# A change to a kernel

A Trainium2 kernel in raw Bass. Each change is traced through the code before it is run; then its result is given, and at the end why.

## The inputs

From the reference program:

~~~python
kernel_name = 'mk_adj_preln_d2_adj_r2_13f6dd'
~~~

The reference program's inputs, by name, type and shape:

~~~text
x: float32 [2048, 512]
adj: float32 [2048, 2048]
L0_gnn_adj_scaling_factor: float32 []
L0_gnn_weight: float32 [512, 512]
L0_gnn_wgt_alpha: float32 []
L0_gnn_act_alpha: float32 []
L0_gnn_act_alpha2: float32 []
~~~

## The kernel

This version passes the check below. Parts that the changes do not touch are left out, as marked.

~~~python
import numpy as np
import concourse.bass as bass
from concourse import mybir
from contextlib import ExitStack
P = 128
N = 2048
D = 512
T = N // P
KD = D // P
W = N // 2
B = W // P
UNITS = 2 * T
PAIR = 2 * N
RING = 6
EARLY = 6
ACT_LEVELS = 2 ** 4 - 1
WGT_LEVELS = 2 ** 3 - 1
SA = 256.0
SG = 256.0
SZ = 32.0
GROUPS = (0, 2, 6, 10, T)
LATE_GROUPS = (0, 13, 15, T)
MAGIC = 1.5 * 2.0 ** 23
EPS = 1e-5
ACT_COPIES = 4
def gnn_kernel(nc, x, adj, adj_scale, weight, wgt_alpha, act_alpha, act_alpha2, out):
    f32, f16 = mybir.dt.float32, mybir.dt.float16
    ALU, ACT = mybir.AluOpType, mybir.ActivationFunctionType
    ds = bass.ds
    ctx = ExitStack()
    with ctx:
        def sb(name, cols, dt=f32):
            return ctx.enter_context(nc.sbuf_tensor(name, [P, cols], dt))
        def pb(name, cols, dt=f32):
            return ctx.enter_context(nc.psum_tensor(name, [P, cols], dt))
        def sem(name):
            return ctx.enter_context(nc.semaphore(name))
        at = sb("at", T * PAIR, f16)
        feat = sb("feat", T * D)
# ... lines 40 to 45 left out
        tmp = sb("tmp", 2 * D)
# ... lines 47 to 49 left out
        mean_of = sb("mean_of", P)
# ... lines 51 to 57 left out
        mv3 = mv[:, :].rearrange("p (t two) -> p t two", two=2)
        pause = sb("pause", 1)
# ... lines 60 to 62 left out
        nt2 = sb("nt2", 2 * T)
        rowsum = sb("rowsum", UNITS)
        mask = sb("mask", T)
        rd = sb("rd", T)
        shift = sb("shift", T)
        cz = sb("cz", T)
        wstat = sb("wstat", 4)
        def late(tile, off, cols, dt):
            v = at[:, tile * PAIR + off:tile * PAIR + off + cols * (2 if dt == f32 else 1)]
            return v.bitcast(f32) if dt == f32 else v
        acc = late(15, 0, N, f32)
        w_raw = late(14, 0, KD * D, f32)
        w_int = late(13, 0, KD * D, f16)
        hq = [late(13, 2048 + 1024 * k, 2 * D, f16) for k in range(2)]
        xq = [late(12, 2048 * k, 2 * D, f32) for k in range(2)]
        sq = [late(11, 2048 * k, 2 * D, f32) for k in range(2)]
        hT = [late(10, 1024 * k, 2 * D, f16) for k in range(2)]
        ps_a = pb("ps_a", 2 * D)
        ps_b = pb("ps_b", 2 * D)
        ps_p = pb("ps_p", 2 * D)
        ps_h = pb("ps_h", D)
        ps_m = pb("ps_m", D)
        BANK = [ps_a[:, 0:D], ps_a[:, D:2 * D], ps_b[:, 0:D], ps_b[:, D:2 * D], ps_h[:, :], ps_m[:, :],
                ps_p[:, 0:D], ps_p[:, D:2 * D]]
        def turn_bank(u):
            return ps_a if u < EARLY or u % 2 == 0 else ps_b
        def turn_before(u):
            return u if u <= EARLY else u - 1
        hT_ps_bank = [ps_h[:, :].bitcast(f16), ps_m[:, :].bitcast(f16)]
        def sup_bank(t):
            return ps_b[:, (t % 2) * D:(t % 2 + 1) * D]
        def l0_bank(r):
            return ps_p[:, (r % 2) * D:(r % 2 + 1) * D]
        scal_in = sem("scal_in")
        w_in = [sem("w_in0"), sem("w_in1")]
        x_in = [sem(f"x_in{n}") for n in range(T // 2)]
        a_arr = [sem(f"a_arr{k}") for k in range(RING)]
        s_arr = [sem(f"s_arr{k}") for k in range(4)]
        x1_stored = [sem(f"x1_stored{t}") for t in range(T)]
        x1_back = [sem(f"x1_back{k}") for k in range(4)]
        out_stored = sem("out_stored")
        consts = sem("consts")
        chain = sem("chain")
# ... lines 106 to 122 left out
        sup_clamped = sem("sup_clamped")
        sq_ready = sem("sq_ready")
        turned = sem("turned")
        rs_done = sem("rs_done")
        athi = sem("athi")
        atlo = sem("atlo")
        acc_done = sem("acc_done")
        col_ps = sem("col_ps")
        prod_done = sem("prod_done")
        x1_ready = sem("x1_ready")
        gt_ready = sem("gt_ready")
        ghi = sem("ghi")
        g_ready = sem("g_ready")
        sum_ready = sem("sum_ready")
        shi = sem("shi")
        slo = sem("slo")
        half_used = sem("half_used")
        z_ps = sem("z_ps")
        zhi = sem("zhi")
# ... lines 142 to 144 left out
        block = ctx.enter_context(nc.Block())
        x_tiles = x.rearrange("(t p) d -> p t d", p=P)
        out_tiles = out.rearrange("(t p) d -> p t d", p=P)
        feat3 = feat[:, :].rearrange("p (t d) -> p t d", d=D)
        at4 = at[:, :].rearrange("p (r two i) -> p r two i", two=2, i=N)
        def unit_in(u):
            k = u % RING
            return a_in[:, k * W:(k + 1) * W] if k < 4 else splitf[:, (k - 4) * W:(k - 3) * W]
        SLOT = (2, 3, 0, 1)
        def sum_in(v):
            k = SLOT[v % 4]
            return a_in[:, k * W:(k + 1) * W]
        def used(v):
            return v - v // T + 1
        def part(k, lo):
            return split[:, (2 * k + lo) * W:(2 * k + lo + 1) * W]
        def at_half(r, lo, h):
            return at[:, r * PAIR + lo * N + h * W:r * PAIR + lo * N + (h + 1) * W]
        def at_block(r, lo, j):
            return at[:, ds(r * PAIR + lo * N + j * P, P)]
        def at_across(h, lo, j):
            return at4[:, B * h:B * (h + 1), lo, j * P:(j + 1) * P]
        def g_part(t, lo):
            return featp[:, ds(t * 2 * D + lo * D, D)]
        def z_part(j, lo):
            if j < B:
                return small[:, (2 * j + lo) * D:(2 * j + lo + 1) * D]
            return zp[:, (2 * (j - B) + lo) * D:(2 * (j - B) + lo + 1) * D]
        def arrivals(u):
            return 16 * (u // RING + 1)
        @block.sync
        def _(sp):
            for h in range(2):
                sp.dma_start(w_raw[:, 2 * h * D:2 * (h + 1) * D].rearrange("p (k d) -> p k d", d=D),
                             weight.rearrange("(k p) d -> p k d", p=P)[:, 2 * h:2 * h + 2, :]).then_inc(w_in[h], 16)
            for n in range(T // 2):
                sp.dma_start(feat3[:, 2 * n:2 * n + 2, :], x_tiles[:, 2 * n:2 * n + 2, :]).then_inc(x_in[n], 16)
            def rows(u):
                sp.dma_start(unit_in(u), adj[(u // 2) * P:(u // 2 + 1) * P, (u % 2) * W:(u % 2 + 1) * W])\
                  .then_inc(a_arr[u % RING], 16)
            def rows_again(u):
                sp.wait_ge(turned, u - RING + 1)
                sp.wait_ge(rs_done, u - RING + 1)
                sp.wait_ge(acc_done, u - RING + 1)
                rows(u)
            def store_x1(t):
                sp.wait_ge(x1_ready, t + 1)
                sp.dma_start(out_tiles[:, t:t + 1, :], feat3[:, t:t + 1, :]).then_inc(x1_stored[t], 16)
            def sums(v):
                h, j = v // T, v % T
                sp.dma_start(sum_in(v), adj[j * P:(j + 1) * P, h * W:(h + 1) * W]).then_inc(s_arr[v % 4], 16)
            def first_sums(v, last_user):
                sp.wait_ge(turned, last_user + 1)
                sp.wait_ge(rs_done, last_user + 1)
                sp.wait_ge(acc_done, last_user + 1)
                sums(v)
            for u in range(RING):
                rows(u)
            for u in range(RING, 2 * RING):
                rows_again(u)
            for r in range(10):
                rows_again(2 * r + 2 * RING)
                rows_again(2 * r + 2 * RING + 1)
                store_x1(r)
            first_sums(0, 26)
            first_sums(1, 27)
            store_x1(10)
            store_x1(11)
            first_sums(2, 30)
            first_sums(3, 31)
            store_x1(12)
            for v in range(4, UNITS):
                if v in (4, 5, 6):
                    store_x1(v + 9)
                sp.wait_ge(slo, v - 3)
                sums(v)
            sp.wait_ge(z_ps, 2 * B)
            for k in range(4):
                for t in range(4 * k, 4 * k + 4):
                    sp.wait_ge(x1_stored[t], 16)
                sp.dma_start(feat3[:, 4 * k:4 * k + 4, :], out_tiles[:, 4 * k:4 * k + 4, :]).then_inc(x1_back[k], 16)
            for t in range(T):
                sp.wait_ge(y_out, t + 1)
                sp.dma_start(out_tiles[:, t:t + 1, :], feat3[:, t:t + 1, :]).then_inc(out_stored, 16)
            sp.wait_ge(out_stored, 16 * T)
        @block.gpsimd
        def _(pool):
            nc.gpsimd.memset(mean_of[:, :], 1.0 / P).then_inc(consts, 1)
            nc.gpsimd.memset(ident32[:, :], 0.0).then_inc(consts, 1)
            pool.wait_ge(consts, 2)
            nc.gpsimd.affine_select(out=ident32[:, :], in_=ident32[:, :], compare_op=ALU.not_equal, fill=1.0,
                                    base=0, pattern=[[-1, P]], channel_multiplier=1).then_inc(consts, 1)
            pool.wait_ge(consts, 3)
            nc.gpsimd.tensor_copy(ident[:, :], ident32[:, :]).then_inc(consts, 1)
            def rows_out(n):
                pool.wait_ge(xq_ready, n + 1)
                if n >= 2:
                    pool.wait_ge(hT_ps, n - 1)
                nc.gpsimd.tensor_scalar(hq[n % 2], xq[n % 2], -MAGIC, 1.0, ALU.add, ALU.mult).then_inc(hq_ready, 1)
            def support_out(m):
                pool.wait_ge(sup_clamped, m + 1)
                nc.gpsimd.tensor_scalar(small[:, 2 * m * D:2 * (m + 1) * D], sq[m % 2], -MAGIC, 1.0,
                                        ALU.add, ALU.mult).then_inc(sq_ready, 1)
            def accumulate(u):
                half = acc[:, (u % 2) * W:(u % 2 + 1) * W]
                pool.wait_ge(a_arr[u % RING], arrivals(u))
                if u < 2:
                    nc.gpsimd.tensor_scalar(half, unit_in(u), 0.0, 1.0, ALU.add, ALU.mult).then_inc(acc_done, 1)
                else:
                    pool.wait_ge(acc_done, u - 1)
                    nc.gpsimd.tensor_tensor(half, half, unit_in(u), ALU.add).then_inc(acc_done, 1)
            for n in range(T // 2):
                rows_out(n)
                if n >= 3:
                    support_out(n - 3)
            for m in range(T // 2 - 3, T // 2):
                support_out(m)
            for u in range(UNITS):
                accumulate(u)
        @block.scalar
        def _(act):
            for n, v in enumerate((adj_scale, wgt_alpha, act_alpha, act_alpha2)):
                act.dma_start(scal[:, n:n + 1], v.partition_broadcast(P)).then_inc(scal_in, 16)
            def root(n, a, b):
                act.wait_ge(var_ready, n)
                nc.scalar.activation(nt1[:, a:b], var[:, a:b], ACT.Sqrt).then_inc(sd_ready, 1)
            def row_sum(u):
                act.wait_ge(a_arr[u % RING], arrivals(u))
                if u:
                    act.wait_ge(rs_done, u)
                nc.scalar.activation(junk, unit_in(u), ACT.Copy, accum_out=rowsum[:, u:u + 1]).then_inc(rs_done, 1)
            def hi_turned(u):
                act.wait_ge(turned, u + 1)
                nc.scalar.activation(at_half(u // 2, 0, u % 2), turn_bank(u)[:, :], ACT.Copy, scale=SA)\
                  .then_inc(athi, 1)
            def normalise(n):
                if 2 * n in GROUPS:
                    act.wait_ge(shift_ready, GROUPS.index(2 * n) + 1)
                if n >= 2:
                    act.wait_ge(hq_ready, n - 1)
                for t in (2 * n, 2 * n + 1):
                    last = nc.scalar.activation(xq[n % 2][:, (t % 2) * D:(t % 2 + 1) * D], feat[:, t * D:(t + 1) * D],
                                                ACT.Relu, bias=shift[:, t:t + 1], scale=rd[:, t:t + 1])
                last.then_inc(xn_ready, 1)
            def copy_transposes(m):
                act.wait_ge(hT_ps, m + 1)
                if m >= 2:
                    act.wait_ge(sup_ps, 2 * (m - 1))
                nc.scalar.activation(hT[m % 2], hT_ps_bank[m % 2], ACT.Copy).then_inc(hT_ready, 1)
            def scale_support(m):
                for t in (2 * m, 2 * m + 1):
                    act.wait_ge(sup_ps, t + 1)
                    if m >= 2:
                        act.wait_ge(sq_ready, m - 1)
                    nc.scalar.activation(sq[m % 2][:, (t % 2) * D:(t % 2 + 1) * D], sup_bank(t), ACT.Identity,
                                         bias=pos_magic, scale=c_sup).then_inc(sup_out, 1)
            def group_root(g):
                root(g + 1, GROUPS[g] + (g > 0), GROUPS[g + 1] + 1)
# ... lines 303 to 332 left out
            normalise(7)
            hi_turned(4)
            scale_support(5)
            hi_turned(5)
            scale_support(6)
            scale_support(7)
            for u in range(EARLY):
                row_sum(u)
            for u in range(EARLY, UNITS):
                row_sum(u)
                if u == UNITS - 2:
                    act.wait_ge(col_ps, 1)
                hi_turned(u)
            def late_root(g):
                root(5 + g, 0 if g == 0 else T + LATE_GROUPS[g], T + LATE_GROUPS[g + 1])
            def g_hi(t):
                act.wait_ge(x1_stored[t], 16)
                act.wait_ge(gt_ready, t + 1)
                nc.scalar.activation(g_part(t, 0), tmp[:, (t % 2) * D:(t % 2 + 1) * D], ACT.Relu).then_inc(ghi, 1)
            def sum_hi(v):
                act.wait_ge(sum_ready, v + 1)
                if v >= 2 and (v - 2) % T == T - 1:
                    act.wait_ge(z_ps, B * ((v - 2) // T + 1))
                elif v >= 2:
                    act.wait_ge(half_used, used(v - 2))
                nc.scalar.activation(part(v % 2, 0), sum_in(v), ACT.Copy).then_inc(shi, 1)
            def z_hi(t):
                act.wait_ge(z_ps, t + 1)
                nc.scalar.activation(z_part(t, 0), BANK[t % B], ACT.Copy, scale=cz[:, t:t + 1]).then_inc(zhi, 1)
            late_root(0)
            act.wait_ge(acc_done, UNITS)
            sum_hi(0)
            g_hi(0)
            sum_hi(1)
            g_hi(1)
            g_hi(2)
            late_root(1)
            for v in range(2, T):
                sum_hi(v)
                if v + 1 < T:
                    g_hi(v + 1)
                if v == 2:
                    late_root(2)
            sum_hi(T)
            sum_hi(T + 1)
            for t in range(B):
                z_hi(t)
            for v in range(T + 2, UNITS):
                sum_hi(v)
# ... lines 382 to 384 left out
        def _(dve):
            count = [0]
            def link(ins, fill=None):
                ins.then_inc(chain, 1)
                count[0] += 1
                if fill:
                    fill()
                dve.wait_ge(chain, count[0])
            def newton(n, a, b, fill=()):
                fill = list(fill) + [None] * (5 - len(fill))
                s = (lambda t: t[:, a:b])
                dve.wait_ge(sd_ready, n)
                link(nc.vector.reciprocal(s(inv), s(nt1)), fill[0])
                link(nc.vector.tensor_tensor(s(nt2), s(inv), s(inv), ALU.mult), fill[1])
                link(nc.vector.tensor_tensor(s(nt2), s(nt2), s(var), ALU.mult), fill[2])
                link(nc.vector.tensor_scalar(s(nt2), s(nt2), -0.5, 1.5, ALU.mult, ALU.add), fill[3])
                link(nc.vector.tensor_tensor(s(inv), s(inv), s(nt2), ALU.mult), fill[4])
            nc.vector.memset(pos_magic, MAGIC).then_inc(magic_set, 1)
            def stats(t):
                return st[:, 24 + 6 * (t % 4):30 + 6 * (t % 4)]
            def bn(t):
                if t % 2 == 0:
                    dve.wait_ge(x_in[t // 2], 16)
                return nc.vector.bn_stats(stats(t), feat[:, t * D:(t + 1) * D])
            def aggr(n, fill=None):
                for t in (2 * n, 2 * n + 1):
                    last = nc.vector.bn_aggr(mv[:, 2 * t:2 * t + 2], stats(t))
                link(last, fill)
            def group_var(a, b):
                nc.vector.tensor_scalar(var[:, a + 1:b + 1], mv3[:, a:b, 1], EPS, None, ALU.add).then_inc(var_ready, 1)
            def group_scale(n, a, b, fill=()):
                skip = 1 if a else 0
                newton(n, a + skip, b + 1, fill[:5])
                link(nc.vector.tensor_scalar(rd[:, a:b], inv[:, a + 1:b + 1], c_act, None, ALU.mult),
                     fill[5] if len(fill) > 5 else None)
                nc.vector.scalar_tensor_tensor(shift[:, a:b], mv3[:, a:b, 0], -1.0, rd[:, a:b],
                                               ALU.mult, ALU.mult).then_inc(shift_ready, 1)
            def quantise(n):
                dve.wait_ge(xn_ready, n + 1)
                nc.vector.tensor_scalar(xq[n % 2], xq[n % 2], float(ACT_LEVELS), MAGIC, ALU.min, ALU.add)\
                  .then_inc(xq_ready, 1)
            def copy_transposes(m):
                dve.wait_ge(hT_ps, m + 1)
                dve.wait_ge(sup_ps, 2 * (m - 1))
                nc.vector.tensor_copy(hT[m % 2], hT_ps_bank[m % 2]).then_inc(hT_moved, 1)
            def clip_support(m):
                dve.wait_ge(sup_out, 2 * m + 2)
                nc.vector.tensor_scalar(sq[m % 2], sq[m % 2], MAGIC, MAGIC + ACT_LEVELS, ALU.max, ALU.min)\
                  .then_inc(sup_clamped, 1)
            def round_weights(h):
                half = w_raw[:, 2 * h * D:2 * (h + 1) * D]
                dve.wait_ge(w_scaled, h + 1)
                return nc.vector.tensor_scalar(half, half, MAGIC, MAGIC + WGT_LEVELS, ALU.add, ALU.min)
            def weights_out(h):
                nc.vector.tensor_scalar(w_int[:, 2 * h * D:2 * (h + 1) * D], w_raw[:, 2 * h * D:2 * (h + 1) * D],
                                        MAGIC - WGT_LEVELS, -MAGIC, ALU.max, ALU.add).then_inc(w_ready, 1)
            def lo_turned(u):
                dve.wait_ge(athi, u + 1)
                nc.vector.scalar_tensor_tensor(at_half(u // 2, 1, u % 2), turn_bank(u)[:, :], SA,
                                               at_half(u // 2, 0, u % 2), ALU.mult, ALU.subtract).then_inc(atlo, 1)
            for k in range(KD):
                if k % 2 == 0:
                    dve.wait_ge(w_in[k // 2], 16)
                last = nc.vector.bn_stats(st[:, 6 * k:6 * k + 6], w_raw[:, k * D:(k + 1) * D])
            link(last)
            nc.vector.bn_aggr(wstat[:, 0:2], st[:, 0:6 * KD]).then_inc(wst_ready, 1)
            bn(0)
            dve.wait_ge(wst_ready, 1)
            dve.wait_ge(wst_ps, 1)
            link(nc.vector.tensor_tensor(wstat[:, 2:3], wstat[:, 0:1], ps_m[:, 0:1], ALU.subtract))
            nc.vector.scalar_tensor_tensor(wstat[:, 3:4], wstat[:, 2:3], wstat[:, 2:3], wstat[:, 1:2],
                                           ALU.mult, ALU.add).then_inc(wst_ready, 1)
            link(bn(1))
            aggr(0)
            dve.wait_ge(wst_ps, 2)
            nc.vector.tensor_scalar(var[:, 0:1], ps_m[:, 1:2], float(D * D) / float(D * D - 1), None, ALU.mult)
            group_var(GROUPS[0], GROUPS[1])
            dve.wait_ge(scal_in, 64)
            link(nc.vector.reciprocal(rec[:, :], scal[:, :]), lambda: bn(2))
            def scales():
                nc.vector.tensor_scalar(c_act, rec[:, 2:3], float(ACT_LEVELS), None, ALU.mult)
                nc.vector.tensor_scalar(c_sup, scal[:, 2:3], scal[:, 1:2], 1.0 / WGT_LEVELS, ALU.mult, ALU.mult)
                nc.vector.tensor_scalar(c_out, rec[:, 0:1], scal[:, 0:1], scal[:, 3:4], ALU.mult, ALU.mult)
            def more_scales():
                nc.vector.tensor_scalar(c_sup, c_sup, rec[:, 3:4], None, ALU.mult)
                nc.vector.tensor_scalar(c_out, c_out, 1.0 / (ACT_LEVELS * SA), None, ALU.mult)
            def weights_scale():
                nc.vector.tensor_scalar(c_wgt, inv[:, 0:1], rec[:, 1:2], float(WGT_LEVELS), ALU.mult, ALU.mult)
# ... lines 473 to 514 left out
            clip_support(7)
            def x1_tile(r):
                dve.wait_ge(prod_done, r + 1)
                xr = feat[:, r * D:(r + 1) * D]
                nc.vector.scalar_tensor_tensor(xr, l0_bank(r), c_out, xr, ALU.mult, ALU.add).then_inc(x1_ready, 1)
                dve.wait_ge(x1_ready, r + 1)
                link(nc.vector.bn_stats(stats(r), xr))
                nc.vector.bn_aggr(mv[:, 2 * r:2 * r + 2], stats(r))
            for r in range(12):
                lo_turned(2 * r + EARLY)
                x1_tile(r)
                lo_turned(2 * r + EARLY + 1)
            def late_var(g):
                a, b = LATE_GROUPS[g], LATE_GROUPS[g + 1]
                link(nc.vector.memset(pause[:, :], 0.0))
                nc.vector.tensor_scalar(var[:, T + a:T + b], mv3[:, a:b, 1], EPS, None, ALU.add).then_inc(var_ready, 1)
            def late_scale(g):
                a, b = LATE_GROUPS[g], LATE_GROUPS[g + 1]
                newton(5 + g, 0 if g == 0 else T + a, T + b)
                if g == 0:
                    link(nc.vector.tensor_tensor(inv[:, 0:T], inv[:, 0:T], mask[:, :], ALU.mult))
                    nc.vector.tensor_scalar(cz[:, :], inv[:, 0:T], 0.5 * SZ / (SA * SG), None, ALU.mult)
                link(nc.vector.scalar_tensor_tensor(rd[:, a:b], inv[:, T + a:T + b], SG, inv[:, a:b],
                                                    ALU.mult, ALU.mult))
            x1_tile(12)
            lo_turned(30)
            lo_turned(31)
            rs3 = rowsum[:, :].rearrange("p (t two) -> p t two", two=2)
            dve.wait_ge(rs_done, UNITS)
            dve.wait_ge(col_ps, 1)
            link(nc.vector.tensor_tensor(nt2[:, 0:T], rs3[:, :, 0], rs3[:, :, 1], ALU.add))
            link(nc.vector.tensor_scalar(nt2[:, 0:T], nt2[:, 0:T], 0.5, 1.0, ALU.mult, ALU.add))
            link(nc.vector.scalar_tensor_tensor(nt2[:, 0:T], ps_m[:, 0:T], 0.5 * P, nt2[:, 0:T],
                                                ALU.mult, ALU.add))
            link(nc.vector.tensor_scalar(mask[:, :], nt2[:, 0:T], 0.0, None, ALU.is_gt))
            nc.vector.tensor_scalar(var[:, 0:T], nt2[:, 0:T], 1e-30, None, ALU.max)
            late_var(0)
            late_scale(0)
            def g_tile(t):
                if t >= 2:
                    dve.wait_ge(g_ready, t - 1)
                nc.vector.tensor_scalar(tmp[:, (t % 2) * D:(t % 2 + 1) * D], feat[:, t * D:(t + 1) * D],
                                        mv3[:, t, 0:1], rd[:, t:t + 1], ALU.subtract, ALU.mult).then_inc(gt_ready, 1)
            def g_low(t):
                dve.wait_ge(ghi, t + 1)
                nc.vector.scalar_tensor_tensor(g_part(t, 1), tmp[:, (t % 2) * D:(t % 2 + 1) * D], 0.0, g_part(t, 0),
                                               ALU.max, ALU.subtract).then_inc(g_ready, 1)
            def sum_unit(v):
                h, j = v // T, v % T
                u = sum_in(v)
                u3 = u.rearrange("p (t i) -> p t i", i=P)
                dve.wait_ge(s_arr[v % 4], 16 * (v // 4 + 1))
                link(nc.vector.scalar_tensor_tensor(u3, u3, SA, at_across(h, 0, j), ALU.mult, ALU.add))
                last = nc.vector.tensor_tensor(u3, u3, at_across(h, 1, j), ALU.add)
                if j // B == h:
                    link(last)
                    diag = u[:, (j % B) * P:(j % B + 1) * P]
                    last = nc.vector.scalar_tensor_tensor(diag, ident[:, :], 2 * SA, diag, ALU.mult, ALU.add)
                last.then_inc(sum_ready, 1)
            def sum_lo(v):
                dve.wait_ge(shi, v + 1)
                nc.vector.tensor_tensor(part(v % 2, 1), sum_in(v), part(v % 2, 0), ALU.subtract).then_inc(slo, 1)
            def z_lo(t):
                dve.wait_ge(zhi, t + 1)
                nc.vector.scalar_tensor_tensor(z_part(t, 1), BANK[t % B], cz[:, t:t + 1], z_part(t, 0),
                                               ALU.mult, ALU.subtract).then_inc(z_ready, 1)
            sum_unit(0)
            g_tile(0)
            sum_lo(0)
            g_low(0)
            sum_unit(1)
            x1_tile(13)
            g_tile(1)
            sum_lo(1)
            g_low(1)
            sum_unit(2)
            g_tile(2)
            x1_tile(14)
            late_var(1)
            g_low(2)
            g_tile(3)
            x1_tile(15)
            late_var(2)
            sum_lo(2)
            g_low(3)
            late_scale(1)
            sum_unit(3)
            g_tile(4)
            sum_lo(3)
            g_low(4)
            late_scale(2)
            for v in range(4, T):
                sum_unit(v)
                if v + 1 < T:
                    g_tile(v + 1)
                sum_lo(v)
                if v + 1 < T:
                    g_low(v + 1)
            sum_unit(T)
            sum_unit(T + 1)
            sum_lo(T)
# ... lines 616 to 625 left out
            for t in range(T):
                dve.wait_ge(y_done, t + 1)
                dve.wait_ge(x1_back[t // 4], 16)
                xr = feat[:, t * D:(t + 1) * D]
                nc.vector.scalar_tensor_tensor(xr, BANK[t % 2], 1.0 / (SA * SZ), xr, ALU.mult, ALU.add)\
                  .then_inc(y_out, 1)
        @block.tensor
        def _(pe):
# ... lines 634 to 638 left out
            def keep_warm(products):
                for _ in range(products):
                    nc.tensor.matmul(ps_p[:, D:D + P], mean_of[:, :], mean_of[:, :], start=True, stop=True)
            def wait_copied(m):
                if m < ACT_COPIES:
                    pe.wait_ge(hT_ready, m + 1)
                else:
                    pe.wait_ge(hT_moved, m - ACT_COPIES + 1)
            def support(m):
                wait_copied(m)
                for t in (2 * m, 2 * m + 1):
                    if t >= 2:
                        pe.wait_ge(sup_out, t - 1)
                    for k in range(KD):
                        last = nc.tensor.matmul(sup_bank(t), hT[m % 2][:, ((t % 2) * KD + k) * P:((t % 2) * KD + k + 1) * P],
                                                w_int[:, k * D:(k + 1) * D], start=(k == 0), stop=(k == KD - 1))
                    last.then_inc(sup_ps, 1)
            def transpose_rows(n):
                pe.wait_ge(hq_ready, n + 1)
                if n == 1:
                    pe.wait_ge(c_wgt_ready, 1)
                if n >= 2:
                    wait_copied(n - 2)
                for k in range(2 * KD):
                    last = nc.tensor.transpose(hT_ps_bank[n % 2][:, k * P:(k + 1) * P], hq[n % 2][:, k * P:(k + 1) * P],
                                               ident[:, :])
                last.then_inc(hT_ps, 1)
            def turn(u):
                pe.wait_ge(a_arr[u % RING], arrivals(u))
                if turn_before(u):
                    pe.wait_ge(atlo, turn_before(u))
                if u == EARLY + 1:
                    pe.wait_ge(sup_out, T)
                for k in range(B):
                    last = nc.tensor.transpose(turn_bank(u)[:, k * P:(k + 1) * P], unit_in(u)[:, k * P:(k + 1) * P],
                                               ident32[:, :])
                last.then_inc(turned, 1)
            def layer0(r, js):
                if js[0] == 0:
                    if r >= 2:
                        pe.wait_ge(x1_ready, r - 1)
                    pe.wait_ge(atlo, 2 * r + 2)
                for j in js:
                    if r == 0 and j % 2 == 0:
                        pe.wait_ge(sq_ready, j // 2 + 1)
                    for lo in range(2):
                        last = nc.tensor.matmul(l0_bank(r), at_block(r, lo, j), small[:, j * D:(j + 1) * D],
                                                start=(j == 0 and lo == 0), stop=(j == T - 1 and lo == 1))
                if js[-1] == T - 1:
                    last.then_inc(prod_done, 1)
            keep_warm(26)
            transpose_rows(0)
            keep_warm(8)
            pe.wait_ge(w_ready, 2)
            support(0)
            transpose_rows(1)
# ... lines 695 to 726 left out
            turn(EARLY + 1)
            layer0(1, list(range(B, T)))
            for r in range(2, 14):
                turn(2 * r + EARLY - 2)
                layer0(r, list(range(B)))
                turn(2 * r + EARLY - 1)
                if r == 13:
                    pe.wait_ge(acc_done, UNITS)
                    for k in range(T):
                        last = nc.tensor.matmul(ps_m[:, k:k + 1], acc[:, k * P:(k + 1) * P], mean_of[:, 0:1],
                                                start=True, stop=True)
                    last.then_inc(col_ps, 1)
                layer0(r, list(range(B, T)))
            layer0(14, list(range(T)))
            layer0(15, list(range(T)))
            def second(h, first, k, j, v):
                pe.wait_ge(slo, v + 1)
                if h == 0:
                    pe.wait_ge(g_ready, j + 1)
                for t in range(B):
                    if first:
                        if h == 0:
                            if t == 0:
                                pe.wait_ge(atlo, UNITS)
                            if t >= 6:
                                pe.wait_ge(x1_ready, t + 9)
                        else:
                            pe.wait_ge(z_ready, t + 1)
                    for lo, g_lo in ((0, 0), (0, 1), (1, 0)):
                        last = nc.tensor.matmul(BANK[t], part(k, lo)[:, t * P:(t + 1) * P], g_part(j, g_lo),
                                                start=(first and lo + g_lo == 0), stop=False)
                last.then_inc(half_used, 1)
            def second_last(h, k, j, v):
                pe.wait_ge(slo, v + 1)
                if h == 0:
                    pe.wait_ge(g_ready, j + 1)
                for t in range(B):
                    for lo, g_lo in ((0, 0), (0, 1), (1, 0)):
                        last = nc.tensor.matmul(BANK[t], part(k, lo)[:, t * P:(t + 1) * P], g_part(j, g_lo),
                                                start=False, stop=(lo == 1))
                    last.then_inc(z_ps, 1)
            def sweep(h):
                v = T * h
                second(h, True, 0, 0, v)
                second(h, False, 1, 1, v + 1)
                with pe.Fori(1, T // 2 - 1) as c:
                    for k in range(2):
                        second(h, False, k, 2 * c + k, v + 2 * c + k)
                second(h, False, 0, T - 2, v + T - 2)
                second_last(h, 1, T - 1, v + T - 1)
# ... lines 777 to 796 left out
_INS = ["x", "adj", "L0_gnn_adj_scaling_factor", "L0_gnn_weight", "L0_gnn_wgt_alpha", "L0_gnn_act_alpha",
        "L0_gnn_act_alpha2"]
def kernel(**inputs):
# ... lines 800 to 803 left out
    for name in _INS:
# ... lines 805 to 808 left out
        args.append(nc.dram_tensor(f"in_{name}", a.shape, mybir.dt.from_np(a.dtype), kind="ExternalInput").ap())
    args.append(nc.dram_tensor("out_0", (N, D), mybir.dt.float32, kind="ExternalOutput").ap())
# ... lines 811 to 814 left out
~~~

## The check

Each version is built for the chip and then run in the instruction-level simulator with its race detector on. The run must end, and the outputs must be finite and agree with the reference within bounds. A version can fail by a data race, a semaphore race, a deadlock, NaN or inf, wrong values, a read of memory that it has not written, or a refusal by the build. The simulator fills memory that was never written with NaN and refuses most reads of bytes that still belong to an earlier tile.

## Change 1, to the kernel above

~~~diff
--- before.py
+++ after.py
@@ -13,6 +13,7 @@
 PAIR = 2 * N
 RING = 6
 EARLY = 6
+AHEAD = 14
 ACT_LEVELS = 2 ** 4 - 1
 WGT_LEVELS = 2 ** 3 - 1
 SA = 256.0
@@ -25,7 +26,7 @@
 ACT_COPIES = 4
 def gnn_kernel(nc, x, adj, adj_scale, weight, wgt_alpha, act_alpha, act_alpha2, out):
     f32, f16 = mybir.dt.float32, mybir.dt.float16
-    ALU, ACT = mybir.AluOpType, mybir.ActivationFunctionType
+    ALU, ACT, AXIS = mybir.AluOpType, mybir.ActivationFunctionType, mybir.AxisListType
     ds = bass.ds
     ctx = ExitStack()
     with ctx:
@@ -67,10 +68,12 @@
         shift = sb("shift", T)
         cz = sb("cz", T)
         wstat = sb("wstat", 4)
+        colp = sb("colp", UNITS * B)
+        late_shift = sb("late_shift", T)
+        cols = sb("cols", T)
         def late(tile, off, cols, dt):
             v = at[:, tile * PAIR + off:tile * PAIR + off + cols * (2 if dt == f32 else 1)]
             return v.bitcast(f32) if dt == f32 else v
-        acc = late(15, 0, N, f32)
         w_raw = late(14, 0, KD * D, f32)
         w_int = late(13, 0, KD * D, f16)
         hq = [late(13, 2048 + 1024 * k, 2 * D, f16) for k in range(2)]
@@ -92,11 +95,13 @@
         def sup_bank(t):
             return ps_b[:, (t % 2) * D:(t % 2 + 1) * D]
         def l0_bank(r):
+            if r >= 14:
+                return (ps_h, ps_m)[r - 14][:, :]
             return ps_p[:, (r % 2) * D:(r % 2 + 1) * D]
         scal_in = sem("scal_in")
         w_in = [sem("w_in0"), sem("w_in1")]
         x_in = [sem(f"x_in{n}") for n in range(T // 2)]
-        a_arr = [sem(f"a_arr{k}") for k in range(RING)]
+        a_arr = [sem(f"a_arr{k}") for k in range(AHEAD)]
         s_arr = [sem(f"s_arr{k}") for k in range(4)]
         x1_stored = [sem(f"x1_stored{t}") for t in range(T)]
         x1_back = [sem(f"x1_back{k}") for k in range(4)]
@@ -126,12 +131,11 @@
         rs_done = sem("rs_done")
         athi = sem("athi")
         atlo = sem("atlo")
-        acc_done = sem("acc_done")
-        col_ps = sem("col_ps")
         prod_done = sem("prod_done")
         x1_ready = sem("x1_ready")
         gt_ready = sem("gt_ready")
         ghi = sem("ghi")
+        late_ready = sem("late_ready")
         g_ready = sem("g_ready")
         sum_ready = sem("sum_ready")
         shi = sem("shi")
@@ -148,9 +152,15 @@
         feat3 = feat[:, :].rearrange("p (t d) -> p t d", d=D)
         at4 = at[:, :].rearrange("p (r two i) -> p r two i", two=2, i=N)
         def unit_in(u):
-            k = u % RING
+            if EARLY <= u < AHEAD:
+                tile = (15, 9, 8, 7)[(u - EARLY) // 2]
+                return late(tile, u % 2 * 2 * W, W, f32)
+            k = u % RING if u < EARLY else (u - AHEAD) % RING
             return a_in[:, k * W:(k + 1) * W] if k < 4 else splitf[:, (k - 4) * W:(k - 3) * W]
+        def before(u):
+            return u - AHEAD if u < AHEAD + RING else u - RING
         SLOT = (2, 3, 0, 1)
+        LAST_USER = [max(u for u in range(AHEAD, UNITS) if (u - AHEAD) % RING == k) for k in SLOT]
         def sum_in(v):
             k = SLOT[v % 4]
             return a_in[:, k * W:(k + 1) * W]
@@ -170,8 +180,10 @@
             if j < B:
                 return small[:, (2 * j + lo) * D:(2 * j + lo + 1) * D]
             return zp[:, (2 * (j - B) + lo) * D:(2 * (j - B) + lo + 1) * D]
+        def arr_sem(u):
+            return a_arr[u] if u < AHEAD else a_arr[(u - AHEAD) % RING]
         def arrivals(u):
-            return 16 * (u // RING + 1)
+            return 16 if u < AHEAD else 16 * ((u - AHEAD) // RING + 2)
         @block.sync
         def _(sp):
             for h in range(2):
@@ -181,11 +193,10 @@
                 sp.dma_start(feat3[:, 2 * n:2 * n + 2, :], x_tiles[:, 2 * n:2 * n + 2, :]).then_inc(x_in[n], 16)
             def rows(u):
                 sp.dma_start(unit_in(u), adj[(u // 2) * P:(u // 2 + 1) * P, (u % 2) * W:(u % 2 + 1) * W])\
-                  .then_inc(a_arr[u % RING], 16)
+                  .then_inc(arr_sem(u), 16)
             def rows_again(u):
-                sp.wait_ge(turned, u - RING + 1)
-                sp.wait_ge(rs_done, u - RING + 1)
-                sp.wait_ge(acc_done, u - RING + 1)
+                sp.wait_ge(turned, before(u) + 1)
+                sp.wait_ge(rs_done, before(u) + 1)
                 rows(u)
             def store_x1(t):
                 sp.wait_ge(x1_ready, t + 1)
@@ -196,22 +207,17 @@
             def first_sums(v, last_user):
                 sp.wait_ge(turned, last_user + 1)
                 sp.wait_ge(rs_done, last_user + 1)
-                sp.wait_ge(acc_done, last_user + 1)
                 sums(v)
-            for u in range(RING):
+            for u in range(AHEAD):
                 rows(u)
-            for u in range(RING, 2 * RING):
+            for u in range(AHEAD, UNITS):
                 rows_again(u)
-            for r in range(10):
-                rows_again(2 * r + 2 * RING)
-                rows_again(2 * r + 2 * RING + 1)
-                store_x1(r)
-            first_sums(0, 26)
-            first_sums(1, 27)
-            store_x1(10)
-            store_x1(11)
-            first_sums(2, 30)
-            first_sums(3, 31)
+                if u % 2 and u >= 17:
+                    store_x1((u - 17) // 2)
+            for t in range(8, 12):
+                store_x1(t)
+            for v in range(4):
+                first_sums(v, LAST_USER[v])
             store_x1(12)
             for v in range(4, UNITS):
                 if v in (4, 5, 6):
@@ -245,22 +251,12 @@
                 pool.wait_ge(sup_clamped, m + 1)
                 nc.gpsimd.tensor_scalar(small[:, 2 * m * D:2 * (m + 1) * D], sq[m % 2], -MAGIC, 1.0,
                                         ALU.add, ALU.mult).then_inc(sq_ready, 1)
-            def accumulate(u):
-                half = acc[:, (u % 2) * W:(u % 2 + 1) * W]
-                pool.wait_ge(a_arr[u % RING], arrivals(u))
-                if u < 2:
-                    nc.gpsimd.tensor_scalar(half, unit_in(u), 0.0, 1.0, ALU.add, ALU.mult).then_inc(acc_done, 1)
-                else:
-                    pool.wait_ge(acc_done, u - 1)
-                    nc.gpsimd.tensor_tensor(half, half, unit_in(u), ALU.add).then_inc(acc_done, 1)
             for n in range(T // 2):
                 rows_out(n)
                 if n >= 3:
                     support_out(n - 3)
             for m in range(T // 2 - 3, T // 2):
                 support_out(m)
-            for u in range(UNITS):
-                accumulate(u)
         @block.scalar
         def _(act):
             for n, v in enumerate((adj_scale, wgt_alpha, act_alpha, act_alpha2)):
@@ -269,7 +265,7 @@
                 act.wait_ge(var_ready, n)
                 nc.scalar.activation(nt1[:, a:b], var[:, a:b], ACT.Sqrt).then_inc(sd_ready, 1)
             def row_sum(u):
-                act.wait_ge(a_arr[u % RING], arrivals(u))
+                act.wait_ge(arr_sem(u), arrivals(u))
                 if u:
                     act.wait_ge(rs_done, u)
                 nc.scalar.activation(junk, unit_in(u), ACT.Copy, accum_out=rowsum[:, u:u + 1]).then_inc(rs_done, 1)
@@ -336,21 +332,29 @@
             hi_turned(5)
             scale_support(6)
             scale_support(7)
-            for u in range(EARLY):
-                row_sum(u)
             for u in range(EARLY, UNITS):
-                row_sum(u)
-                if u == UNITS - 2:
-                    act.wait_ge(col_ps, 1)
+                if u < 2 * EARLY:
+                    row_sum(2 * (u - EARLY))
+                    row_sum(2 * (u - EARLY) + 1)
+                else:
+                    row_sum(u)
                 hi_turned(u)
             def late_root(g):
                 root(5 + g, 0 if g == 0 else T + LATE_GROUPS[g], T + LATE_GROUPS[g + 1])
+            def g_tile(t):
+                act.wait_ge(late_ready, 1 + (t >= LATE_GROUPS[1]) + (t >= LATE_GROUPS[2]))
+                if t >= 2:
+                    act.wait_ge(g_ready, t - 1)
+                nc.scalar.activation(tmp[:, (t % 2) * D:(t % 2 + 1) * D], feat[:, t * D:(t + 1) * D], ACT.Relu,
+                                     bias=late_shift[:, t:t + 1], scale=rd[:, t:t + 1]).then_inc(gt_ready, 1)
             def g_hi(t):
                 act.wait_ge(x1_stored[t], 16)
                 act.wait_ge(gt_ready, t + 1)
-                nc.scalar.activation(g_part(t, 0), tmp[:, (t % 2) * D:(t % 2 + 1) * D], ACT.Relu).then_inc(ghi, 1)
+                nc.scalar.activation(g_part(t, 0), tmp[:, (t % 2) * D:(t % 2 + 1) * D], ACT.Copy).then_inc(ghi, 1)
             def sum_hi(v):
                 act.wait_ge(sum_ready, v + 1)
+                if v == 0:
+                    act.wait_ge(turned, UNITS)
                 if v >= 2 and (v - 2) % T == T - 1:
                     act.wait_ge(z_ps, B * ((v - 2) // T + 1))
                 elif v >= 2:
@@ -360,19 +364,22 @@
                 act.wait_ge(z_ps, t + 1)
                 nc.scalar.activation(z_part(t, 0), BANK[t % B], ACT.Copy, scale=cz[:, t:t + 1]).then_inc(zhi, 1)
             late_root(0)
-            act.wait_ge(acc_done, UNITS)
+            g_tile(0)
             sum_hi(0)
             g_hi(0)
+            g_tile(1)
             sum_hi(1)
             g_hi(1)
+            late_root(1)
+            g_tile(2)
             g_hi(2)
-            late_root(1)
+            late_root(2)
             for v in range(2, T):
+                if v + 1 < T:
+                    g_tile(v + 1)
                 sum_hi(v)
                 if v + 1 < T:
                     g_hi(v + 1)
-                if v == 2:
-                    late_root(2)
             sum_hi(T)
             sum_hi(T + 1)
             for t in range(B):
@@ -438,6 +445,13 @@
             def weights_out(h):
                 nc.vector.tensor_scalar(w_int[:, 2 * h * D:2 * (h + 1) * D], w_raw[:, 2 * h * D:2 * (h + 1) * D],
                                         MAGIC - WGT_LEVELS, -MAGIC, ALU.max, ALU.add).then_inc(w_ready, 1)
+            def column_sum(u):
+                dve.wait_ge(turned, u + 1)
+                nc.vector.tensor_reduce(colp[:, u * B:(u + 1) * B],
+                                        turn_bank(u)[:, :].rearrange("p (b i) -> p b i", i=P), AXIS.X, ALU.add)
+            def column_sum_late(u):
+                both = at4[:, u // 2, :, (u % 2) * W:(u % 2 + 1) * W].rearrange("p two (b i) -> p b two i", i=P)
+                nc.vector.tensor_reduce(colp[:, u * B:(u + 1) * B], both, AXIS.XY, ALU.add)
             def lo_turned(u):
                 dve.wait_ge(athi, u + 1)
                 nc.vector.scalar_tensor_tensor(at_half(u // 2, 1, u % 2), turn_bank(u)[:, :], SA,
@@ -521,8 +535,12 @@
                 link(nc.vector.bn_stats(stats(r), xr))
                 nc.vector.bn_aggr(mv[:, 2 * r:2 * r + 2], stats(r))
             for r in range(12):
+                column_sum(2 * r + EARLY)
                 lo_turned(2 * r + EARLY)
                 x1_tile(r)
+                if r < EARLY:
+                    column_sum_late(r)
+                column_sum(2 * r + EARLY + 1)
                 lo_turned(2 * r + EARLY + 1)
             def late_var(g):
                 a, b = LATE_GROUPS[g], LATE_GROUPS[g + 1]
@@ -536,29 +554,30 @@
                     nc.vector.tensor_scalar(cz[:, :], inv[:, 0:T], 0.5 * SZ / (SA * SG), None, ALU.mult)
                 link(nc.vector.scalar_tensor_tensor(rd[:, a:b], inv[:, T + a:T + b], SG, inv[:, a:b],
                                                     ALU.mult, ALU.mult))
+                nc.vector.scalar_tensor_tensor(late_shift[:, a:b], mv3[:, a:b, 0], -1.0, rd[:, a:b],
+                                               ALU.mult, ALU.mult).then_inc(late_ready, 1)
+            link(nc.vector.memset(pause[:, :], 0.0))
+            link(nc.vector.tensor_scalar(colp[:, 0:EARLY * B], colp[:, 0:EARLY * B], 1.0 / SA, None, ALU.mult))
+            column_sum(30)
+            lo_turned(30)
             x1_tile(12)
-            lo_turned(30)
+            column_sum(31)
             lo_turned(31)
             rs3 = rowsum[:, :].rearrange("p (t two) -> p t two", two=2)
+            link(nc.vector.memset(pause[:, :], 0.0))
+            nc.vector.tensor_reduce(cols[:, :], colp[:, :].rearrange("p (r t) -> p t r", t=T), AXIS.X, ALU.add)
             dve.wait_ge(rs_done, UNITS)
-            dve.wait_ge(col_ps, 1)
             link(nc.vector.tensor_tensor(nt2[:, 0:T], rs3[:, :, 0], rs3[:, :, 1], ALU.add))
+            link(nc.vector.tensor_tensor(nt2[:, 0:T], nt2[:, 0:T], cols[:, :], ALU.add))
             link(nc.vector.tensor_scalar(nt2[:, 0:T], nt2[:, 0:T], 0.5, 1.0, ALU.mult, ALU.add))
-            link(nc.vector.scalar_tensor_tensor(nt2[:, 0:T], ps_m[:, 0:T], 0.5 * P, nt2[:, 0:T],
-                                                ALU.mult, ALU.add))
             link(nc.vector.tensor_scalar(mask[:, :], nt2[:, 0:T], 0.0, None, ALU.is_gt))
             nc.vector.tensor_scalar(var[:, 0:T], nt2[:, 0:T], 1e-30, None, ALU.max)
             late_var(0)
             late_scale(0)
-            def g_tile(t):
-                if t >= 2:
-                    dve.wait_ge(g_ready, t - 1)
-                nc.vector.tensor_scalar(tmp[:, (t % 2) * D:(t % 2 + 1) * D], feat[:, t * D:(t + 1) * D],
-                                        mv3[:, t, 0:1], rd[:, t:t + 1], ALU.subtract, ALU.mult).then_inc(gt_ready, 1)
             def g_low(t):
                 dve.wait_ge(ghi, t + 1)
-                nc.vector.scalar_tensor_tensor(g_part(t, 1), tmp[:, (t % 2) * D:(t % 2 + 1) * D], 0.0, g_part(t, 0),
-                                               ALU.max, ALU.subtract).then_inc(g_ready, 1)
+                nc.vector.tensor_tensor(g_part(t, 1), tmp[:, (t % 2) * D:(t % 2 + 1) * D], g_part(t, 0),
+                                        ALU.subtract).then_inc(g_ready, 1)
             def sum_unit(v):
                 h, j = v // T, v % T
                 u = sum_in(v)
@@ -579,34 +598,24 @@
                 nc.vector.scalar_tensor_tensor(z_part(t, 1), BANK[t % B], cz[:, t:t + 1], z_part(t, 0),
                                                ALU.mult, ALU.subtract).then_inc(z_ready, 1)
             sum_unit(0)
-            g_tile(0)
+            x1_tile(13)
             sum_lo(0)
             g_low(0)
             sum_unit(1)
-            x1_tile(13)
-            g_tile(1)
+            x1_tile(14)
+            late_var(1)
             sum_lo(1)
             g_low(1)
+            late_scale(1)
             sum_unit(2)
-            g_tile(2)
-            x1_tile(14)
-            late_var(1)
-            g_low(2)
-            g_tile(3)
             x1_tile(15)
             late_var(2)
+            g_low(2)
+            late_scale(2)
             sum_lo(2)
             g_low(3)
-            late_scale(1)
-            sum_unit(3)
-            g_tile(4)
-            sum_lo(3)
-            g_low(4)
-            late_scale(2)
-            for v in range(4, T):
+            for v in range(3, T):
                 sum_unit(v)
-                if v + 1 < T:
-                    g_tile(v + 1)
                 sum_lo(v)
                 if v + 1 < T:
                     g_low(v + 1)
@@ -664,7 +673,7 @@
                                                ident[:, :])
                 last.then_inc(hT_ps, 1)
             def turn(u):
-                pe.wait_ge(a_arr[u % RING], arrivals(u))
+                pe.wait_ge(arr_sem(u), arrivals(u))
                 if turn_before(u):
                     pe.wait_ge(atlo, turn_before(u))
                 if u == EARLY + 1:
@@ -675,7 +684,7 @@
                 last.then_inc(turned, 1)
             def layer0(r, js):
                 if js[0] == 0:
-                    if r >= 2:
+                    if 2 <= r < 14:
                         pe.wait_ge(x1_ready, r - 1)
                     pe.wait_ge(atlo, 2 * r + 2)
                 for j in js:
@@ -730,12 +739,6 @@
                 turn(2 * r + EARLY - 2)
                 layer0(r, list(range(B)))
                 turn(2 * r + EARLY - 1)
-                if r == 13:
-                    pe.wait_ge(acc_done, UNITS)
-                    for k in range(T):
-                        last = nc.tensor.matmul(ps_m[:, k:k + 1], acc[:, k * P:(k + 1) * P], mean_of[:, 0:1],
-                                                start=True, stop=True)
-                    last.then_inc(col_ps, 1)
                 layer0(r, list(range(B, T)))
             layer0(14, list(range(T)))
             layer0(15, list(range(T)))
@@ -748,8 +751,8 @@
                         if h == 0:
                             if t == 0:
                                 pe.wait_ge(atlo, UNITS)
-                            if t >= 6:
-                                pe.wait_ge(x1_ready, t + 9)
+                            if t >= 4:
+                                pe.wait_ge(x1_ready, (15, 16, 13, 14)[t - 4])
                         else:
                             pe.wait_ge(z_ready, t + 1)
                     for lo, g_lo in ((0, 0), (0, 1), (1, 0)):
~~~

### Trace

1. The diff, in order.
 - `AHEAD = 14`, `AXIS`; new SBUF `colp` (256 fp32), `late_shift` (16), `cols` (16); view `acc` removed.
 - `l0_bank(14/15)` moves to `ps_h`/`ps_m`.
 - `a_arr` grows to 14; `acc_done`, `col_ps` go; `late_ready` comes.
 - `unit_in`, `before`, `LAST_USER`, `arr_sem`, `arrivals`: units 6..13 land in `at` tiles 15, 9, 8, 7.
 - Sync loops are rewritten; Pool accumulation is removed.
 - ACT: row sums are doubled up for units 0..11; `g_tile` moves to ACT; `g_hi` becomes Copy; a `turned` wait is added in `sum_hi(0)`.
 - DVE: `column_sum`, `column_sum_late`, `cols`, `late_shift`; a new tail order.
 - PE: column matmuls removed; `layer0` and `second` waits altered.

2. Slots. Units 0..5 use ring slots 0..5; 6,7 tile 15; 8,9 tile 9; 10,11 tile 8; 12,13 tile 7. Offset `u % 2 * 2 * W` is 0 or 2048 fp16, and W fp32 fills 2048 of the 4096, so a tile is filled exactly. The printed late views occupy tiles 10 to 14, so only the deleted `acc` held tile 15.
 Unit 14 takes slot 0, before(14)=0; 19 slot 5, before 5; 20 slot 0, before 14; 31 slot 5, before 25. `arrivals`: 16 for u<14, 32 for 14..19, 48 for 20..25, 64 for 26..31. Each refill waits `turned` and `rs_done` of its old user, so a wait for 16 on `a_arr[0]` cannot be served by unit 14.

3. Is raw data in tile 7 overwritten too early? `hi_turned(14)` is its first writer. On ACT, u=6..11 run row sums 0..11, then u=12, 13, 14 one each; `row_sum(14)` waits `rs_done` 14, so 12 and 13 are read. `turned` 15 covers PE's turns of 12 and 13. Tiles 8, 9 and 15 are first written at u=16, 18, 30, later still.

4. Sync deadlock? `store_x1((u-17)//2)` follows odd u: 17 gives 0, 31 gives 7. `store_x1(7)` needs `x1_tile(7)`, which stands behind `lo_turned(20)` and `prod_done` 8; units through 31 are already queued. After u=17, `x1_tile(0)` needs units up to 6 or 7, preloaded. `rows_again(20)` needs `rs_done` 15, and ACT reaches row_sum(14) using only loaded units. No cycle.
 LAST_USER for slots 2,3,0,1 evaluates to 28, 29, 26, 27. Slots 4,5 (units 30, 31) alias the split area: `sum_hi(0)` writes it, and the new `act.wait_ge(turned, UNITS)` covers PE; the row sums are covered because `late_root(0)` waits a `var_ready` that DVE raises after `rs_done` 32.

5. Column sums. Block k of a turned unit has adj columns on partitions and rows on the free axis, so a reduction over X gives column partials. `colp` index u*8+k viewed as `(r t)` with t=16 gives r=u//2, t=(u%2)*8+k, which is the column tile. Units 6..31 are raw; units 0..5 sum hi+lo, scaled by SA, and columns 0..47 are multiplied by 1/SA. DVE calls: r=0..11 gives 6..29, then 30, 31; late gives 0..5. All 32 are written once.
 `column_sum_late(r)` reads unit r in fp16; `x1_tile(r)` waited for `prod_done` r+1, after PE's `atlo` 2r+2, so both halves have landed. The old 0.5*P times the mean equals 0.5 times the sum, matching (rows + cols)*0.5+1.
 The Trainium skill (VectorE page) warns that the pipeline drain does not make a same-engine read-after-write safe. Before the `colp` scaling and before the `cols` reduction stands `link(nc.vector.memset(pause...))`; the `cols` write is followed by a linked `nt2` add before it is read. The visible intervening linked instructions cover these reads.
 Operands: the late input is [p, b, two, i], reduced XY to 8 fp32 values; X reduces a [p, 8, 128] PSUM view. One PSUM input, fp32 output.

6. Is a PSUM bank touched by two engines at once? `column_sum(u)` waits `turned` u+1 and reads `turn_bank(u)`. `hi_turned(u)` on ACT waits the same value and reads the same two banks. Nothing orders these two reads. The Trainium skill's PSUM page says ScalarE-read with VectorE-read on one bank and quadrant collides on silicon. Both accesses are reads, so a memory-order detector finds no writer; whether this simulator counts reads against reads as a bank conflict is not shown by the code. PE's rewrite of the bank waits `atlo`, and `lo_turned(u)` follows `column_sum(u)` on DVE and needs `athi` u+1, so no write meets either read. This remains an open risk.

7. Layer-0 banks. `layer0(14)` writes `ps_h`, `layer0(15)` `ps_m`; their earlier users (hT transposes, weight statistics) ended long before, and `col_ps` use of `ps_m` is gone. `second` waits: BANK[4]=`ps_h` wants 15 (tile 14), BANK[5]=`ps_m` 16, BANK[6]=`ps_p` low 13 (tile 12), BANK[7] 14. All match. Banks 0..3 wait `atlo` 32, after column_sum(31) on DVE.

8. Turn tail. turn(30) needs `atlo` 29, from lo(28) in r=11; then DVE cs(30), lo(30), x1(12), cs(31), lo(31). turn(31) needs `atlo` 30, from lo(29). layer0(13) needs `x1_ready` 12. No cycle.

9. `g_tile` on ACT: Relu(rd*x - mean*rd) equals the old product clipped at 0; `late_shift` follows a linked `rd` and raises `late_ready`. Counts: t<13 wants 1, 13 and 14 want 2, 15 wants 3. Tile 14's feat is complete before late_scale(1). Reuse of `tmp` waits `g_ready` t-1. `g_hi(t)` waits `gt_ready` t+1 and `x1_stored[t]` before overwriting.

10. The late sequence. DVE: su0, x1(13), sum_lo0, g_low0, su1, x1(14), var1, sum_lo1, g_low1, scale1. Scale1 needs `sd_ready` 6, from late_root(1) after g_hi(1): met. Then su2, x1(15), var2, g_low2: ACT g_tile(2) wants `g_ready` 1, met. late_root(2) follows g_hi(2) and serves scale2. sum_lo2 needs sum_hi(2), which needs g_tile(3) (`g_ready` 2) and `half_used` 1; PE's second wants `x1_ready` 16, already raised. g_low3 follows. At v=12, g_tile(13) wants `late_ready` 2, and g_hi(13) wants the store issued before sums(4). No cycle.

11. Weighing. Growth of about 1.1 KiB is small, and the total cannot be formed because allocations are left out. Indices, counts, waits and arithmetic hold. The riskiest new access is `column_sum(u)` reading the PSUM bank that `hi_turned(u)` reads; against writers it is closed by `pe.wait_ge(atlo, turn_before(u))`. Read against read is the only remaining doubt, and the forecast leans to a pass, with a bank conflict the leading alternative.

Verdict before the run: it passes the check (chance of passing: 66 in 100).

### Result

The version failed with a data race.

~~~text
PsumBankConflict: PSUM bank conflict (core 0): Activation READ(ps_a) and the earlier DVE READ(ps_a) both use PSUM bank 0, partitions 0-31, and nothing orders them: the earlier instruction is DVE instruction #112 and engine Activation is only synchronized with DVE instructions through #111.
Prior Instruction I-1022 : DVE TensorReduce wait:S[turned]>=7 out=[dt.float32@colp_set+48:[[256, 128], [1, 8]]] in=[dt.float32@ps_a_set:[[1024, 128], [128, 8], [1, 128]]] op=AluOpType.add axis=AxisListType.X 
Current Instruction I-448 : ACT Activation wait:S[turned]>=7 out=[dt.float16@at_set+12288:[[65536, 128], [1, 1024]]] in=[dt.float32@ps_a_set:[[1024, 128], [1, 1024]], 0, 256, 0] func=ActivationFunctionType.Copy  update:S[athi]++1
~~~

## Trying a fix

Step 6 names this fault: DVE #112, the `TensorReduce` of `column_sum(6)`, and the Activation of `hi_turned(6)` both read `ps_a` after `turned` >= 7. The repair must order both reads; `athi` u + 1 does, and the adjacent `lo_turned(u)` waits for it anyway.

~~~diff
--- before.py
+++ after.py
@@ -447,5 +447,5 @@
                                         MAGIC - WGT_LEVELS, -MAGIC, ALU.max, ALU.add).then_inc(w_ready, 1)
             def column_sum(u):
-                dve.wait_ge(turned, u + 1)
+                dve.wait_ge(athi, u + 1)
                 nc.vector.tensor_reduce(colp[:, u * B:(u + 1) * B],
                                         turn_bank(u)[:, :].rearrange("p (b i) -> p b i", i=P), AXIS.X, ALU.add)
~~~

Every `column_sum(u)` now follows the completed ACT read and, through it, the PE turn. Each call stands directly before `lo_turned(u)`, so the earlier wait adds no cycle. The bank's next turn waits for `atlo` raised behind both DVE reads, which also orders the next ACT read. What remains is a fault that the first one hid, in the late tail, the tile 7 to 9 landings or left-out views; counts there recount correctly. Chance of passing: 84 in 100.

The patched version passed the check.

The run confirms that ordering `column_sum(u)` after ACT's copy clears the report and that no second fault showed; the patched version was not run on a chip. The patch cures the fault and keeps the whole change. It gives up only the overlap of the reduction with that copy, which was the fault. The reverse order would also do, but ACT would then need a semaphore raised by the reduction.

## Why change 1 failed

The deciding rule stands in the Trainium skill's PSUM page: two engines may not access one bank and quadrant at once, reads against reads included. That page reports ScalarE-read with VectorE-read raising `PSUM_COLLISION` on a chip and mostly giving wrong data when the streams overlap. Before the change, DVE read these turned units in `lo_turned(u)`, whose wait for `athi` protected them. This kernel on a chip: not run.

The trace in hindsight. Step 6 found the exact pair and wrote "Nothing orders these two reads", then left it as an open risk because "a memory-order detector finds no writer" and the code does not show whether the simulator counts reads against reads. The check's text promises a race detector, and the PSUM page that the step cites counts reads against reads as a collision. Together with the two identical `turned` waits, that pointed to a failure before the run. Step 11 then said that the waits hold, which is false for `column_sum(u)`, ranked the certain missing order as a "remaining doubt" and forecast a pass.

Step 5 holds where it says that units 0 to 5 are summed over hi and lo: those halves lie in SBUF, so no PSUM bank is involved there, and the pair arises only for u from 6 to 31.

To carry over. When a change adds a second engine's read of a PSUM tensor, check that semaphores order it, directly or through a chain, against every other engine's access to that bank and quadrant, reads included; waits of two engines for the same producer count do not by themselves order the two with each other.
